# A change to a kernel

A Trainium2 kernel in raw Bass. Each change is traced through the code before it is run; then its result is given, and at the end why.

## The inputs

From the reference program:

~~~python
kernel_name = 'mk_macaron_d1_jaxref_r8_ec3ba4'
_drawn_inputs = setup_inputs
def setup_inputs(seed: int=0):
    np.random.seed(seed)
    _w = jnp.asarray
    def _L0_attn_setup():
        import jax, jax.numpy as jnp
        import numpy as np
        DIM = 128
        NUM_HEADS = 16
        HEAD_DIM = DIM // NUM_HEADS
        ROPE_BASE = 10000.0
        def rope_cos_sin(seq_len, dim):
            inv_freq = 1.0 / ROPE_BASE ** (jnp.arange(0, dim, 2, dtype=jnp.float32) / dim)
            t = jnp.arange(seq_len, dtype=jnp.float32)
            freqs = t[:, None] * inv_freq[None, :]
            emb = jnp.concatenate([freqs, freqs], axis=-1)
            return (jnp.cos(emb), jnp.sin(emb))
        def apply_rotary(x, cos, sin):
            x1 = x[..., ::2]
            x2 = x[..., 1::2]
            x_rot = jnp.stack((-x2, x1), axis=-1).reshape(x.shape)
            return x * cos + x_rot * sin
        key = jax.random.key(seed)
        ks = jax.random.split(key, 5)
        B, L, C = (4, 256, DIM)
        s = 1.0 / np.sqrt(C)
        return {'x': jax.random.normal(ks[0], (B, L, C), dtype=jnp.float32), 'qkv_w': jax.random.normal(ks[1], (3 * C, C), dtype=jnp.float32) * s, 'qkv_b': jax.random.normal(ks[2], (3 * C,), dtype=jnp.float32) * 0.02, 'proj_w': jax.random.normal(ks[3], (C, C), dtype=jnp.float32) * s, 'proj_b': jax.random.normal(ks[4], (C,), dtype=jnp.float32) * 0.02}
    _L0_attn_in = _L0_attn_setup()
    def _L0_ffn_setup():
        import jax, jax.numpy as jnp
        import numpy as np
        DIM = 128
        HIDDEN = 384
        SCALE = 1.0 / 127.0
        def _dequant(w_int, dtype):
            return w_int.astype(dtype) * jnp.asarray(SCALE, dtype)
        key = jax.random.key(seed)
        k_x, k_g, k_u, k_d = jax.random.split(key, 4)
        x = jax.random.normal(k_x, (4, 256, DIM), dtype=jnp.float32)
        w_gate = jax.random.randint(k_g, (HIDDEN, DIM), -127, 128, dtype=jnp.int32)
        w_up = jax.random.randint(k_u, (HIDDEN, DIM), -127, 128, dtype=jnp.int32)
        w_down = jax.random.randint(k_d, (DIM, HIDDEN), -127, 128, dtype=jnp.int32)
        return {'x': x, 'w_gate': w_gate, 'w_up': w_up, 'w_down': w_down}
    _L0_ffn_in = _L0_ffn_setup()
    _d = {'L0_attn_x': _L0_attn_in['x'], 'L0_attn_qkv_w': _L0_attn_in['qkv_w'], 'L0_attn_qkv_b': _L0_attn_in['qkv_b'], 'L0_attn_proj_w': _L0_attn_in['proj_w'], 'L0_attn_proj_b': _L0_attn_in['proj_b'], 'L0_ffn_w_gate': _L0_ffn_in['w_gate'], 'L0_ffn_w_up': _L0_ffn_in['w_up'], 'L0_ffn_w_down': _L0_ffn_in['w_down']}
    _x0 = _d['L0_attn_x']
    _d['L0_attn_x'] = jax.random.normal(jax.random.fold_in(jax.random.key(seed), 1), (16, 512, 128), dtype=_x0.dtype)
    del _x0
    return _d
def setup_inputs(seed=0):
    import zlib
    import numpy as np
    out = dict(_drawn_inputs(seed))
    spreads = {}
    factors = {'L0_attn_qkv_w': 8.0, 'L0_attn_qkv_b': 8.0, 'L0_attn_proj_w': 8.0, 'L0_attn_proj_b': 200.0}
    for name, (base, spread) in spreads.items():
        noise = np.random.default_rng([zlib.crc32(name.encode()), seed]).standard_normal(out[name].shape)
        drawn = base * np.exp(spread * noise) if base else spread * noise
        out[name] = jnp.asarray(drawn.astype(out[name].dtype))
    for name, factor in factors.items():
        out[name] = (out[name] * factor).astype(out[name].dtype)
    return out
~~~

## The kernel

This version passes the check below. Parts that the changes do not touch are left out, as marked.

~~~python
from contextlib import ExitStack
import concourse.bass as bass
from concourse import mybir
F32 = mybir.dt.float32
F32R = mybir.dt.float32r
I32 = mybir.dt.int32
ALU = mybir.AluOpType
ACT = mybir.ActivationFunctionType
AX_X = mybir.AxisListType.X
P = 128
B, L, C = 16, 512, 128
H, D = 16, 8
T = L // P
HID = 384
J = HID // P
GROUPS = H // 4
STRIP = 32
PARTS = 4
MAX_ROW = PARTS - 1
TILES = 4 * T
LEAD = 9
SLOTS = B * GROUPS
EPS = 1e-5
W_SCALE = 1.0 / 127.0
Q_SCALE = float(D) ** -0.5
N_DENSE = 3
EVERY_SLOT = {1: ["pv_0"], 4: ["pv_1"], 7: ["pv_2", "negMax"], 9: ["maxT"], 10: ["pv_3", "maxRows"],
              11: ["oCopy"], 12: ["oT"], 13: ["vAug"], 14: ["oDiv"]}
BY_GROUP = [
    {0: ["load", "down1_0"], 1: ["down1_1"], 2: ["down1_2"], 3: ["down1_3"], 4: ["ffn1"], 5: ["stats2_0"],
     6: ["stats2_1"], 7: ["aggr2", "norm2"], 14: ["xT2"], 15: ["qkv_0"]},
    {1: ["qkv_1"], 2: ["qkv_2"], 3: ["qkv_3"], 4: ["rope"], 5: ["attnT"], 6: ["proj"], 8: ["attnAdd"],
     9: ["stats3_0"], 10: ["stats3_1"], 11: ["aggr3", "norm3", "res"]},
    {0: ["kT"], 1: ["kSplit"], 2: ["qT"], 3: ["qSplit", "place", "xT3"], 4: ["gate2_0"], 5: ["silu2_0", "stats1_0"], 6: ["up2_0"],
     7: ["hid2_0", "gate2_1", "stats1_1"], 8: ["silu2_1", "up2_1", "aggr1", "norm1"], 9: ["hid2_1"], 10: ["gate2_2"],
     11: ["silu2_2", "up2_2"], 12: ["hid2_2"], 13: ["down2_0"], 15: ["down2_1"]},
    {0: ["down2_2"], 2: ["down2_3"], 3: ["ffn2", "store"], 5: ["xT1"], 6: ["gate1_0"], 7: ["silu1_0"], 8: ["up1_0"],
     9: ["hid1_0", "gate1_1"], 10: ["silu1_1", "up1_1"], 11: ["hid1_1"], 12: ["gate1_2"], 13: ["silu1_2", "up1_2"],
     14: ["hid1_2"]},
]
TWO_AHEAD = ("load", "stats1", "aggr1", "norm1", "xT1", "gate1", "silu1", "up1", "hid1")
ONE_AHEAD = ("down1", "ffn1", "stats2", "aggr2", "norm2", "res", "xT2", "qkv", "rope",
             "kT", "kSplit", "qT", "qSplit", "place")
def steps(b):
    out = []
    def exists(slot):
        return 0 <= slot < SLOTS
    for g in range(GROUPS):
        s = GROUPS * b + g
        for i in range(TILES):
            if exists(s):
                out.append(("exp", g, i))
            for what in BY_GROUP[g].get(i, []):
                kind = what.split("_")[0]
                ahead = 2 if kind in TWO_AHEAD else 1 if kind in ONE_AHEAD else -1
                if 0 <= b + ahead < B:
                    out.append((what,))
            if exists(s + (i + LEAD) // TILES + 1):
                out.append(("max", g, i + LEAD))
            for what in EVERY_SLOT.get(i, []):
                if exists(s - 1 if what in ("pv_0", "pv_1", "pv_2", "pv_3", "oCopy", "oT", "oDiv") else s + 1):
                    out.append((what, g))
    return out
DENSE_USERS = ("maxT", "oT", "xT1", "xT2", "xT3", "kT", "qT", "attnT", "proj", "down1_0", "down2_0",
               "qkv_0", "qkv_1", "qkv_2", "qkv_3") + tuple(
                   f"{k}{f}_{j}" for k in ("gate", "up") for f in (1, 2) for j in range(J))
SPLITS = ("xT1", "xT3", "kT", "qT")
FIRST, LAST = 1, 12
def number_uses():
    use, gate, stat, split = {}, {}, {}, {}
    for b in range(-2, B + 1):
        for st in steps(b):
            for table, member in ((use, st[0] in DENSE_USERS), (gate, st[0].startswith("gate")),
                                  (stat, st[0].startswith("aggr")), (split, st[0] in SPLITS)):
                if member:
                    table[st, b] = len(table)
    return use, gate, stat, split
class Batch:
    def __init__(self, first, turn=None):
        self.first, self.turn = first, turn
    def value(self, per_batch, plus):
        v = per_batch * self.first + plus
        return v if self.turn is None else self.turn * (2 * per_batch) + v
    def counted(self, table, key, per=1, plus=0):
        v = table[key, self.first]
        if self.turn is None:
            return v // per + plus
        grow = table[key, self.first + 2] - v
        assert grow % per == 0 and grow == table[key, self.first + 4] - table[key, self.first + 2]
        return self.turn * (grow // per) + (v // per + plus)
def macaron_layer(nc, x, qkv_w, qkv_b, proj_w, proj_b, w_gate, w_up, w_down, rope_cos, rope_sin, out):
    USE, GATE, STAT, SPLIT = number_uses()
    with ExitStack() as ctx:
        def sb(name, shape, dt=F32):
            return ctx.enter_context(nc.sbuf_tensor(name, shape, dt))
        def ps(name):
            return ctx.enter_context(nc.psum_tensor(name, [P, L], F32))
        def sem(name):
            return ctx.enter_context(nc.semaphore(name))
# ... lines 100 to 108 left out
        w_hi = {k: sb(f"w_{k}_hi", [P, HID], F32R) for k in ("gate", "up")}
        w_lo = {k: sb(f"w_{k}_lo", [P, HID], F32R) for k in ("gate", "up")}
# ... lines 111 to 116 left out
        x_in = [sb(f"x_in{k}", [P, T, C]) for k in range(2)]
        x_ffn1 = sb("x_ffn1", [P, T, C])
        x_res = [sb(f"x_res{k}", [P, T, C]) for k in range(2)]
        x_attn = sb("x_attn", [P, T, C])
        y_out = sb("y_out", [P, T, C])
# ... lines 122 to 132 left out
        qkv = [sb(f"qkv{k}", [P, T, 3 * C]) for k in range(2)]
# ... lines 134 to 142 left out
        oT = sb("oT", [P, L])
        recip = [sb(f"recip{k}", [P, T, 4]) for k in range(2)]
        attn = [sb(f"attn{k}", [P, T, C]) for k in range(2)]
        attnT = sb("attnT", [P, L])
# ... lines 147 to 149 left out
        dense_ps = [ps(f"dense_ps{k}") for k in range(N_DENSE)]
# ... lines 151 to 160 left out
        x_loaded = [sem(f"x_loaded{k}") for k in range(2)]
        stored = sem("stored")
        dense_ready = sem("dense_ready")
        dense_read = [sem(f"dense_read{k}") for k in range(N_DENSE)]
# ... lines 165 to 167 left out
        stats_ready = [sem(f"stats_ready{k}") for k in range(3)]
        var_ready = sem("var_ready")
        rstd_ready = [sem(f"rstd_ready{k}") for k in range(3)]
        hat_ready = [sem(f"hat_ready{k}") for k in range(3)]
        res_ready = sem("res_ready")
        rope_part = sem("rope_part")
        rot_ready = sem("rot_ready")
        bias_v = sem("bias_v")
        placed = [sem(f"placed{g}") for g in range(GROUPS)]
# ... lines 177 to 188 left out
        SET_ONCE = 11
        PLACE_DMAS = 7
        def wait(eng, s, value):
            if not (isinstance(value, int) and value <= 0):
                eng.wait_ge(s, value)
        def settle(eng):
            eng.sem_inc(passed, 1)
        def wait_dense(eng, st, b):
            wait(eng, dense_ready, b.counted(USE, st, plus=1))
        def bank(st, b):
            return USE[st, b.first] % N_DENSE
        def wait_read(eng, st, b):
            wait(eng, dense_read[bank(st, b)], b.counted(USE, st, per=N_DENSE, plus=1))
        def slot(b, g):
            return Batch(b.first + g // GROUPS, b.turn), g % GROUPS
        def max_tile(b, st):
            return *slot(b, st[1] + 1 + st[2] // TILES), st[2] % TILES
        def head_strip(hs):
            return slice(STRIP * hs, STRIP * (hs + 1))
        def tile(t):
            return slice(t * P, (t + 1) * P)
        def flat(t):
            return t[:].rearrange("p t c -> p (t c)")
        def program(run, eng):
            for b in range(-2, FIRST):
                for st in steps(b):
                    run(st, Batch(b))
            with eng.Fori(0, (LAST - FIRST + 1) // 2) as turn:
                for b in (FIRST, FIRST + 1):
                    for st in steps(b):
                        run(st, Batch(b, turn))
            for b in range(LAST + 1, B + 1):
                for st in steps(b):
                    run(st, Batch(b))
        x_d = x.rearrange("b (p t) c -> b p t c", t=T)
        out_d = out.rearrange("b (p t) c -> b p t c", t=T)
        block = ctx.enter_context(nc.Block())
        @block.sync
        def _(sp):
            def move(dst, src):
                return sp.dma_start(dst.bitcast(F32), src.bitcast(F32))
# ... lines 230 to 242 left out
            sp.dma_start(sin_t[:], rope_sin.rearrange("(p t) d -> p t d", t=T)).then_inc(tables_in, 16)
            sp.wait_ge(set_once, SET_ONCE)
            for n in range(2):
                move(operand["k"][n][MAX_ROW:P:16, :, :], ones[:].unsqueeze(1).broadcast_to([8, GROUPS, L])).then_inc(ones_placed, 16)
            def run(st, b):
                what = st[0]
                if what == "load":
                    if b.turn is None and b.first < 0:
                        return
                    wait(sp, hat_ready[1], b.value(1, 1))
                    n = b.first % 2
                    sp.dma_start(x_in[n][:], x_d[b.value(1, 2)]).then_inc(x_loaded[n], 16)
                elif what == "store":
                    wait_read(sp, ("down2_0",), b)
                    sp.dma_start(out_d[b.value(1, -1)], y_out[:]).then_inc(stored, 16)
                elif what == "place":
                    n = (b.first + 1) % 2
                    wait_read(sp, ("qT",), b)
                    for g in range(GROUPS):
                        for k, parts in (("q", (hi, hi, lo)), ("k", (hi, lo, hi))):
                            for part, src in enumerate(parts):
                                move(operand[k][n][part:P:PARTS, g, :], src[k][head_strip(g), :]).then_inc(placed[g], 16)
                        move(operand["q"][n][MAX_ROW:P:16, g, :], zeros[:]).then_inc(placed[g], 16)
            program(run, sp)
            sp.wait_ge(stored, 16 * B)
        @block.gpsimd
        def _(pool):
# ... lines 270 to 276 left out
            for n in range(2):
                nc.gpsimd.memset(operand["k"][n][:].bitcast(F32), 0.0).then_inc(set_once, 1)
                nc.gpsimd.memset(operand["q"][n][:].bitcast(F32), 0.0).then_inc(set_once, 1)
                nc.gpsimd.memset(v_aug[n][:, :, :, D:D + 1], 1.0).then_inc(set_once, 1)
                nc.gpsimd.memset(v_aug[n][:, :, :, D + 1:STRIP], 0.0).then_inc(set_once, 1)
            pool.wait_ge(set_once, SET_ONCE)
            pool.wait_ge(tables_in, 16 * 4)
            pool.wait_ge(dequantized, 2)
            def rope_steps(b):
                done = [0]
                def link(ins):
                    done[0] += 1
                    ins.then_inc(rope_part, 1)
                def linked():
                    pool.wait_ge(rope_part, b.value(4, 4 + done[0]))
                wait_read(pool, ("qkv_3",), b)
                buf = qkv[(b.first + 1) % 2]
                qk = buf[:, :, 0:2 * C]
                link(nc.gpsimd.tensor_tensor(qk, qk, b_qkv[:, 0:2 * C].unsqueeze(1).broadcast_to([P, T, 2 * C]), ALU.add))
                linked()
                src = qk.rearrange("p t (h d) -> p t h d", d=D)
                ra = rot_a[:].rearrange("p t (h d) -> p t h d", d=D)
                rb = rot_b[:].rearrange("p t (h d) -> p t h d", d=D)
                link(nc.gpsimd.tensor_tensor(ra, src, cos_t[:].unsqueeze(2).broadcast_to([P, T, 2 * H, D]), ALU.mult))
                for e in range(2):
                    link(nc.gpsimd.tensor_tensor(
                        rb[:, :, :, e::2], src[:, :, :, 1 - e::2],
                        sin_t[:, :, e::2].unsqueeze(2).broadcast_to([P, T, 2 * H, D // 2]), ALU.mult))
                linked()
                nc.gpsimd.tensor_tensor(rot_a[:], rot_a[:], rot_b[:], ALU.add).then_inc(rot_ready, 1)
                v = buf[:, :, 2 * C:3 * C]
                nc.gpsimd.tensor_tensor(v, v, b_qkv[:, 2 * C:3 * C].unsqueeze(1).broadcast_to([P, T, C]),
                                        ALU.add).then_inc(bias_v, 1)
            def run(st, b):
                what = st[0]
                if what.startswith("aggr"):
                    n = int(what[-1]) - 1
                    pool.wait_ge(stats_ready[n], b.value(1, (3, 2, 0)[n]))
                    settle(pool)
                    nc.gpsimd.tensor_scalar(var_eps[n][:], mean_var[n][:, :, 1], EPS, None, ALU.add).then_inc(var_ready, 1)
                    pool.wait_ge(var_ready, b.counted(STAT, st, plus=1))
                    nc.gpsimd.tensor_tensor(rstd[n][:], var_eps[n][:], minus_half[:], ALU.pow).then_inc(rstd_ready[n], 1)
                elif what.startswith("norm"):
                    n = int(what[-1]) - 1
                    src = (x_in[b.first % 2], x_ffn1, x_attn)[n]
                    pool.wait_ge(rstd_ready[n], b.value(1, (3, 2, 0)[n]))
                    settle(pool)
                    for t in range(T):
                        ins = nc.gpsimd.tensor_scalar(x_hat[n][:, t, :], src[:, t, :], mean_var[n][:, t, 0:1],
                                                      rstd[n][:, t:t + 1], ALU.subtract, ALU.mult)
                    ins.then_inc(hat_ready[n], 1)
                elif what == "res":
                    if b.first > 0:
                        wait_read(pool, ("proj",), b)
                    nc.gpsimd.tensor_tensor(x_res[(b.first + 1) % 2][:], x_ffn1[:],
                                            b_proj[:].unsqueeze(1).broadcast_to([P, T, C]),
                                            ALU.add).then_inc(res_ready, 1)
                elif what == "rope":
                    rope_steps(b)
                elif what == "vAug":
                    nb, ng = slot(b, st[1] + 1)
                    pool.wait_ge(bias_v, nb.value(1, 1))
                    wait(pool, pv_done, nb.value(GROUPS, ng - 1))
                    settle(pool)
                    v = qkv[nb.first % 2][:, :, 2 * C + 4 * D * ng:2 * C + 4 * D * (ng + 1)]
                    nc.gpsimd.tensor_copy(v_aug[ng % 2][:, :, :, 0:D],
                                          v.rearrange("p t (h d) -> p t h d", d=D)).then_inc(v_ready, 1)
            program(run, pool)
        @block.scalar
        def _(act):
# ... lines 347 to 353 left out
            def take(dst, st, b):
                wait_dense(act, st, b)
                k = bank(st, b)
                nc.scalar.copy(dst, dense_ps[k][:]).then_inc(dense_read[k], 1)
            def run(st, b):
                what = st[0]
                if what == "exp":
                    g, i = st[1:]
                    if i == 0:
                        wait(act, pv_done, b.value(GROUPS, g - 1))
                    wait(act, expscore_ready, b.value(GROUPS * TILES, TILES * g + i + 1))
                    nc.scalar.activation(probs[g % 2][:, i // T, i % T, :], exp_ps[i % 2][:], ACT.Exp).then_inc(exp_done, 1)
                elif what in SPLITS:
                    wait_dense(act, st, b)
                    if what in ("kT", "qT"):
                        wait(act, placed[GROUPS - 1], b.value(16 * PLACE_DMAS, 16 * PLACE_DMAS))
                    dst = xT_hi[int(what[-1])] if what[0] == "x" else hi[what[0]]
                    nc.scalar.copy(dst[:], dense_ps[bank(st, b)][:]).then_inc(hi_ready, 1)
                elif what == "xT2":
                    take(xT_2[:], st, b)
                elif what == "attnT":
                    take(attnT[:], st, b)
                elif what.startswith("qkv"):
                    wait_dense(act, st, b)
                    k = bank(st, b)
                    nc.scalar.copy(qkv[(b.first + 1) % 2][:, int(what[-1]), :], dense_ps[k][:, 0:3 * C]).then_inc(dense_read[k], 1)
                elif what == "maxT":
                    nb, ng = slot(b, st[1] + 1)
                    wait_dense(act, st, b)
                    wait(act, maxrows_placed[ng % 2], nb.value(32, 16 * (ng // 2)))
                    k = bank(st, b)
                    nc.scalar.copy(max_rows[ng % 2][:], dense_ps[k][0:8, :]).then_inc(dense_read[k], 1)
                elif what == "maxRows":
                    nb, ng = slot(b, st[1] + 1)
                    wait_read(act, ("maxT", st[1]), b)
                    act.dma_start(operand["q"][nb.first % 2][MAX_ROW:P:16, ng, :].bitcast(F32),
                                  max_rows[ng % 2][:].bitcast(F32)).then_inc(maxrows_placed[ng % 2], 16)
                elif what == "oCopy":
                    pb, pg = slot(b, st[1] - 1)
                    wait(act, pv_done, pb.value(GROUPS, pg + 1))
                    if (("oT", pg), pb.first) in USE:
                        wait_dense(act, ("oT", pg), pb)
                    nc.scalar.copy(oT[:], pv_ps[:]).then_inc(o_copied, 1)
                elif what.startswith("gate"):
                    wait_dense(act, st, b)
                    n, j = int(what[4]) - 1, int(what[-1])
                    if b.turn is not None:
                        wait_read(act, (f"gate{2 - n}_{j}",), Batch(b.first - n, b.turn))
                    elif GATE[st, b.first] >= J:
                        (last, lb), = [key for key, at in GATE.items() if at == GATE[st, b.first] - J]
                        wait_read(act, last, Batch(lb))
                    nc.scalar.activation(tanh[:, j, :], dense_ps[bank(st, b)][:], ACT.Tanh, scale=0.5).then_inc(tanh_ready, 1)
            program(run, act)
        @block.vector
        def _(dve):
# ... lines 409 to 417 left out
            def split_lo(dst, high, st, b):
                wait(dve, hi_ready, b.counted(SPLIT, st, plus=1))
                k = bank(st, b)
                nc.vector.tensor_tensor(dst[:], dense_ps[k][:], high[:].bitcast(F32), ALU.subtract).then_inc(dense_read[k], 1)
            def run(st, b):
                what = st[0]
                ahead = (b.first + 1) % 2
                k = bank(st, b) if what in DENSE_USERS else None
                if what == "max":
                    nb, ng, v = max_tile(b, st)
                    wait(dve, maxscore_ready, nb.value(GROUPS * TILES, TILES * ng + v + 1))
                    nc.vector.tensor_reduce(neg_max[ng % 2][:, v % T, v // T:v // T + 1], max_ps[v % 2][:],
                                            AX_X, ALU.max, negate=True).then_inc(max_done, 1)
                elif what == "negMax":
# ... lines 432 to 435 left out
                    nc.vector.tensor_copy(parts[:, :, :, 0].bitcast(F32R), m).then_inc(negmax_hi, 1)
                    wait(dve, negmax_hi, nb.value(GROUPS, ng + 1))
                    nc.vector.tensor_tensor(parts[:, :, :, 1].bitcast(F32R), m, parts[:, :, :, 0],
                                            ALU.subtract).then_inc(negmax_ready, 1)
                elif what == "oDiv":
                    pb, pg = slot(b, st[1] - 1)
                    st = ("oT", st[1])
                    k = bank(st, b)
                    o = dense_ps[k][:].rearrange("p (t h r) -> p t h r", t=T, r=STRIP)
                    wait_dense(dve, st, b)
                    nc.vector.reciprocal(recip[pg % 2][:], o[:, :, :, D]).then_inc(recip_done, 1)
                    wait(dve, recip_done, pb.value(GROUPS, pg + 1))
# ... lines 448 to 460 left out
                elif what.startswith("hid"):
# ... lines 462 to 465 left out
                    nc.vector.tensor_tensor(hid[:, int(what[-1]), :], silu[n % 2][:], dense_ps[k][:],
                                            ALU.mult).then_inc(dense_read[k], 1)
                elif what.startswith("stats"):
                    n, half = int(what[5]) - 1, int(what[-1])
                    src = (x_in[b.first % 2], x_ffn1, x_attn)[n]
                    if half:
                        pass
                    elif n == 0:
                        wait(dve, x_loaded[b.first % 2], b.value(8, 32 if b.first % 2 == 0 else 24))
                    else:
                        wait_read(dve, (("down1_0",), ("proj",))[n - 1], b)
                    for t in (2 * half, 2 * half + 1):
                        nc.vector.bn_stats(stats[n][:, t, :], src[:, t, :]).then_inc(stats_part, 1)
                elif what.startswith("aggr"):
                    n = int(what[-1]) - 1
# ... lines 481 to 485 left out
                elif what == "ffn1":
                    st = ("down1_0",)
                    k = bank(st, b)
                    wait_dense(dve, st, b)
                    wait(dve, res_ready, b.value(1, 1))
                    nc.vector.tensor_tensor(flat(x_ffn1), dense_ps[k][:], flat(x_in[ahead]), ALU.add).then_inc(dense_read[k], 1)
                elif what == "attnAdd":
                    st = ("proj",)
                    k = bank(st, b)
                    wait_dense(dve, st, b)
                    wait(dve, res_ready, b.value(1, 0))
                    nc.vector.tensor_tensor(flat(x_attn), dense_ps[k][:], flat(x_res[ahead]), ALU.add).then_inc(dense_read[k], 1)
                elif what == "ffn2":
                    st = ("down2_0",)
                    k = bank(st, b)
                    wait_dense(dve, st, b)
                    wait(dve, stored, b.value(16, -16))
                    nc.vector.tensor_tensor(flat(y_out), dense_ps[k][:], flat(x_attn), ALU.add).then_inc(dense_read[k], 1)
            program(run, dve)
        @block.tensor
        def _(pe):
# ... lines 507 to 518 left out
            def transposes(st, b, src):
                k = bank(st, b)
                for t in range(T):
                    ins = nc.tensor.transpose(dense_ps[k][:, tile(t)], src(t), ident[:])
                ins.then_inc(dense_ready, 1)
            def run(st, b):
                what = st[0]
                ahead = (b.first + 1) % 2
                if what in DENSE_USERS:
                    k = bank(st, b)
                    wait(pe, dense_read[k], b.counted(USE, st, per=N_DENSE))
                if what == "exp":
                    g, i = st[1:]
# ... lines 532 to 565 left out
                    if t == T - 1:
                        ins.then_inc(pv_done, 1)
                elif what == "oT":
                    pb, pg = slot(b, st[1] - 1)
                    wait(pe, o_copied, pb.value(GROUPS, pg + 1))
                    transposes(st, b, lambda t: oT[:, tile(t)])
                elif what in ("kT", "qT"):
                    pe.wait_ge(rot_ready, b.value(1, 2))
                    at = 0 if what == "qT" else C
                    transposes(st, b, lambda t: rot_a[:, t, at:at + C])
                elif what in ("xT1", "xT2", "xT3"):
                    n = int(what[-1]) - 1
                    pe.wait_ge(hat_ready[n], b.value(1, (3, 2, 0)[n]))
                    transposes(st, b, lambda t: x_hat[n][:, t, :])
                elif what.startswith(("gate", "up")):
                    n, j = {"1": 1, "2": 3}[what[-3]], int(what[-1])
                    w = what[:-3]
                    if j == 0 and w == "gate":
                        wait_read(pe, (f"xT{n}",), b)
                    for m, (a, c) in enumerate(((w_hi, xT_hi), (w_hi, xT_lo), (w_lo, xT_hi))):
                        ins = nc.tensor.matmul(dense_ps[k][:], a[w][:, tile(j)], c[n][:], start=(m == 0), stop=(m == 2))
                    ins.then_inc(dense_ready, 1)
                elif what.startswith("down"):
                    t = int(what[-1])
                    first = (what[:-1] + "0",)
                    k = bank(first, b)
                    if t == 0:
                        wait_read(pe, (f"up{what[4]}_{J - 1}",), Batch(b.first - 1, b.turn) if what[4] == "1" else b)
                    for j in range(J):
                        ins = nc.tensor.matmul(dense_ps[k][:, tile(t)], hid[:, j, tile(t)], w_downT[:, j, :],
                                               start=(j == 0), stop=(j == J - 1))
                    if t == T - 1:
                        ins.then_inc(dense_ready, 1)
                elif what.startswith("qkv"):
                    if what == "qkv_0":
                        wait_read(pe, ("xT2",), b)
                    nc.tensor.matmul(dense_ps[k][:, 0:3 * C], xT_2[:, tile(int(what[-1]))], w_qkvT[:],
                                     start=True, stop=True).then_inc(dense_ready, 1)
                elif what == "attnT":
                    wait_read(pe, ("oT", 0), b)
                    transposes(st, b, lambda t: attn[ahead][:, t, :])
                elif what == "proj":
                    wait_read(pe, ("attnT",), b)
                    for t in range(T):
                        ins = nc.tensor.matmul(dense_ps[k][:, tile(t)], attnT[:, tile(t)], w_projT[:],
# ... lines 611 to 613 left out
_INS = ["L0_attn_x", "L0_attn_qkv_w", "L0_attn_qkv_b", "L0_attn_proj_w", "L0_attn_proj_b",
        "L0_ffn_w_gate", "L0_ffn_w_up", "L0_ffn_w_down"]
def rope_tables():
    import numpy as np
    inv_freq = (np.float32(1.0) / np.float32(10000.0) ** (np.arange(0, D, 2, dtype=np.float32) / np.float32(D))).astype(np.float32)
    freqs = np.arange(L, dtype=np.float32)[:, None] * inv_freq[None, :]
    angle = np.concatenate([freqs, freqs], axis=-1).astype(np.float64)
    sign = np.where(np.arange(D) % 2 == 0, -1.0, 1.0)
    return np.cos(angle).astype(np.float32), (np.sin(angle) * sign).astype(np.float32)
def kernel(**inputs):
# ... lines 624 to 629 left out
    args = [nc.dram_tensor(name, a.shape, mybir.dt.from_np(a.dtype), kind="ExternalInput").ap()
            for name, a in arrays.items()]
    out = nc.dram_tensor("out", (B, L, C), F32, kind="ExternalOutput").ap()
# ... lines 633 to 636 left out
~~~

## The check

Each version is built for the chip and then run in the instruction-level simulator with its race detector on. The run must end, and the outputs must be finite and agree with the reference within bounds. A version can fail by a data race, a semaphore race, a deadlock, NaN or inf, wrong values, a read of memory that it has not written, or a refusal by the build. The simulator fills memory that was never written with NaN and refuses most reads of bytes that still belong to an earlier tile.

## Change 1, to the kernel above

~~~diff
--- before.py
+++ after.py
@@ -24,23 +24,27 @@
 W_SCALE = 1.0 / 127.0
 Q_SCALE = float(D) ** -0.5
 N_DENSE = 3
-EVERY_SLOT = {1: ["pv_0"], 4: ["pv_1"], 7: ["pv_2", "negMax"], 9: ["maxT"], 10: ["pv_3", "maxRows"],
-              11: ["oCopy"], 12: ["oT"], 13: ["vAug"], 14: ["oDiv"]}
+EVERY_SLOT = {0: ["oT"], 2: ["pv_0", "oDiv"], 6: ["pv_1", "negMax"], 8: ["maxT"], 9: ["maxRows"],
+              10: ["pv_2"], 12: ["vAug"], 14: ["pv_3"], 15: ["oCopy"]}
 BY_GROUP = [
-    {0: ["load", "down1_0"], 1: ["down1_1"], 2: ["down1_2"], 3: ["down1_3"], 4: ["ffn1"], 5: ["stats2_0"],
-     6: ["stats2_1"], 7: ["aggr2", "norm2"], 14: ["xT2"], 15: ["qkv_0"]},
-    {1: ["qkv_1"], 2: ["qkv_2"], 3: ["qkv_3"], 4: ["rope"], 5: ["attnT"], 6: ["proj"], 8: ["attnAdd"],
-     9: ["stats3_0"], 10: ["stats3_1"], 11: ["aggr3", "norm3", "res"]},
-    {0: ["kT"], 1: ["kSplit"], 2: ["qT"], 3: ["qSplit", "place", "xT3"], 4: ["gate2_0"], 5: ["silu2_0", "stats1_0"], 6: ["up2_0"],
-     7: ["hid2_0", "gate2_1", "stats1_1"], 8: ["silu2_1", "up2_1", "aggr1", "norm1"], 9: ["hid2_1"], 10: ["gate2_2"],
-     11: ["silu2_2", "up2_2"], 12: ["hid2_2"], 13: ["down2_0"], 15: ["down2_1"]},
-    {0: ["down2_2"], 2: ["down2_3"], 3: ["ffn2", "store"], 5: ["xT1"], 6: ["gate1_0"], 7: ["silu1_0"], 8: ["up1_0"],
-     9: ["hid1_0", "gate1_1"], 10: ["silu1_1", "up1_1"], 11: ["hid1_1"], 12: ["gate1_2"], 13: ["silu1_2", "up1_2"],
-     14: ["hid1_2"]},
+    {0: ["load", "gate2_0"], 1: ["aggr2", "norm2"], 2: ["silu2_0"], 3: ["up2_0"], 4: ["hid2_0", "gate2_1"],
+     5: ["silu2_1"], 6: ["up2_1"], 7: ["hid2_1"], 8: ["gate2_2"], 9: ["silu2_2", "xT2"], 10: ["up2_2"], 11: ["hid2_2"],
+     12: ["qkv_0"], 13: ["qkv_1"], 15: ["qkv_2"]},
+    {0: ["qkv_3"], 1: ["rope"], 3: ["down2_0"], 5: ["down2_1"], 7: ["down2_2"], 9: ["down2_3"], 11: ["ffn2", "store", "attnT"],
+     13: ["proj", "kT"], 15: ["kSplit", "qT"]},
+    {0: ["attnAdd"], 1: ["qSplit", "place"], 2: ["stats3_0"], 3: ["stats3_1"], 4: ["aggr3", "norm3", "res", "xT1"],
+     6: ["gate1_0"], 7: ["silu1_0"], 9: ["up1_0"], 10: ["hid1_0"], 12: ["xT3"], 13: ["gate1_1"], 14: ["silu1_1"],
+     15: ["up1_1", "stats1_0"]},
+    {0: ["hid1_1"], 1: ["stats1_1"], 3: ["aggr1", "norm1", "gate1_2"], 4: ["silu1_2"], 5: ["up1_2"], 6: ["hid1_2"], 7: ["down1_0"],
+     8: ["down1_1"], 11: ["down1_2"], 12: ["down1_3"], 13: ["ffn1"], 14: ["stats2_0"], 15: ["stats2_1"]},
 ]
-TWO_AHEAD = ("load", "stats1", "aggr1", "norm1", "xT1", "gate1", "silu1", "up1", "hid1")
-ONE_AHEAD = ("down1", "ffn1", "stats2", "aggr2", "norm2", "res", "xT2", "qkv", "rope",
-             "kT", "kSplit", "qT", "qSplit", "place")
+AHEAD = {"load": 3, "stats1": 3, "aggr1": 3, "norm1": 3,
+         "xT1": 2, "gate1": 2, "silu1": 2, "up1": 2, "hid1": 2, "down1": 2, "ffn1": 2, "stats2": 2,
+         "aggr2": 1, "norm2": 1, "xT2": 1, "qkv": 1, "rope": 1, "kT": 1, "kSplit": 1, "qT": 1, "qSplit": 1,
+         "place": 1, "res": 1,
+         "attnT": -1, "proj": -1, "attnAdd": -1, "stats3": -1, "aggr3": -1, "norm3": -1, "xT3": -1,
+         "gate2": -2, "silu2": -2, "up2": -2, "hid2": -2, "down2": -2, "ffn2": -2, "store": -2}
+SLOT_AHEAD = {"maxT": 1, "maxRows": 1, "negMax": 1, "vAug": 1, "pv": -1, "oCopy": -1, "oT": -2, "oDiv": -2}
 def steps(b):
     out = []
     def exists(slot):
@@ -51,24 +55,24 @@
             if exists(s):
                 out.append(("exp", g, i))
             for what in BY_GROUP[g].get(i, []):
-                kind = what.split("_")[0]
-                ahead = 2 if kind in TWO_AHEAD else 1 if kind in ONE_AHEAD else -1
-                if 0 <= b + ahead < B:
+                if 0 <= b + AHEAD[what.split("_")[0]] < B:
                     out.append((what,))
             if exists(s + (i + LEAD) // TILES + 1):
                 out.append(("max", g, i + LEAD))
             for what in EVERY_SLOT.get(i, []):
-                if exists(s - 1 if what in ("pv_0", "pv_1", "pv_2", "pv_3", "oCopy", "oT", "oDiv") else s + 1):
+                if exists(s + SLOT_AHEAD[what.split("_")[0]]):
                     out.append((what, g))
     return out
+ORDER = steps(B // 2)
 DENSE_USERS = ("maxT", "oT", "xT1", "xT2", "xT3", "kT", "qT", "attnT", "proj", "down1_0", "down2_0",
                "qkv_0", "qkv_1", "qkv_2", "qkv_3") + tuple(
                    f"{k}{f}_{j}" for k in ("gate", "up") for f in (1, 2) for j in range(J))
 SPLITS = ("xT1", "xT3", "kT", "qT")
-FIRST, LAST = 1, 12
+BATCHES = range(-max(AHEAD.values()), B - min(AHEAD.values()))
+FIRST, LAST = 2, 11
 def number_uses():
     use, gate, stat, split = {}, {}, {}, {}
-    for b in range(-2, B + 1):
+    for b in BATCHES:
         for st in steps(b):
             for table, member in ((use, st[0] in DENSE_USERS), (gate, st[0].startswith("gate")),
                                   (stat, st[0].startswith("aggr")), (split, st[0] in SPLITS)):
@@ -199,6 +203,10 @@
             return USE[st, b.first] % N_DENSE
         def wait_read(eng, st, b):
             wait(eng, dense_read[bank(st, b)], b.counted(USE, st, per=N_DENSE, plus=1))
+        def work(st, b):
+            return Batch(b.first + AHEAD.get(st[0].split("_")[0], 0), b.turn)
+        def since(st, b, earlier):
+            return b if ORDER.index(earlier) < ORDER.index(st) else Batch(b.first - 1, b.turn)
         def slot(b, g):
             return Batch(b.first + g // GROUPS, b.turn), g % GROUPS
         def max_tile(b, st):
@@ -210,14 +218,14 @@
         def flat(t):
             return t[:].rearrange("p t c -> p (t c)")
         def program(run, eng):
-            for b in range(-2, FIRST):
+            for b in range(BATCHES[0], FIRST):
                 for st in steps(b):
                     run(st, Batch(b))
             with eng.Fori(0, (LAST - FIRST + 1) // 2) as turn:
                 for b in (FIRST, FIRST + 1):
                     for st in steps(b):
                         run(st, Batch(b, turn))
-            for b in range(LAST + 1, B + 1):
+            for b in range(LAST + 1, BATCHES[-1] + 1):
                 for st in steps(b):
                     run(st, Batch(b))
         x_d = x.rearrange("b (p t) c -> b p t c", t=T)
@@ -246,17 +254,18 @@
                 move(operand["k"][n][MAX_ROW:P:16, :, :], ones[:].unsqueeze(1).broadcast_to([8, GROUPS, L])).then_inc(ones_placed, 16)
             def run(st, b):
                 what = st[0]
+                wb = work(st, b)
                 if what == "load":
-                    if b.turn is None and b.first < 0:
+                    if wb.turn is None and wb.first < 2:
                         return
-                    wait(sp, hat_ready[1], b.value(1, 1))
-                    n = b.first % 2
-                    sp.dma_start(x_in[n][:], x_d[b.value(1, 2)]).then_inc(x_loaded[n], 16)
+                    sp.wait_ge(hat_ready[1], wb.value(1, -1))
+                    n = wb.first % 2
+                    sp.dma_start(x_in[n][:], x_d[wb.value(1, 0)]).then_inc(x_loaded[n], 16)
                 elif what == "store":
                     wait_read(sp, ("down2_0",), b)
-                    sp.dma_start(out_d[b.value(1, -1)], y_out[:]).then_inc(stored, 16)
+                    sp.dma_start(out_d[wb.value(1, 0)], y_out[:]).then_inc(stored, 16)
                 elif what == "place":
-                    n = (b.first + 1) % 2
+                    n = wb.first % 2
                     wait_read(sp, ("qT",), b)
                     for g in range(GROUPS):
                         for k, parts in (("q", (hi, hi, lo)), ("k", (hi, lo, hi))):
@@ -282,15 +291,15 @@
             pool.wait_ge(set_once, SET_ONCE)
             pool.wait_ge(tables_in, 16 * 4)
             pool.wait_ge(dequantized, 2)
-            def rope_steps(b):
+            def rope_steps(b, wb):
                 done = [0]
                 def link(ins):
                     done[0] += 1
                     ins.then_inc(rope_part, 1)
                 def linked():
-                    pool.wait_ge(rope_part, b.value(4, 4 + done[0]))
+                    pool.wait_ge(rope_part, wb.value(4, done[0]))
                 wait_read(pool, ("qkv_3",), b)
-                buf = qkv[(b.first + 1) % 2]
+                buf = qkv[wb.first % 2]
                 qk = buf[:, :, 0:2 * C]
                 link(nc.gpsimd.tensor_tensor(qk, qk, b_qkv[:, 0:2 * C].unsqueeze(1).broadcast_to([P, T, 2 * C]), ALU.add))
                 linked()
@@ -309,30 +318,31 @@
                                         ALU.add).then_inc(bias_v, 1)
             def run(st, b):
                 what = st[0]
+                wb = work(st, b)
                 if what.startswith("aggr"):
                     n = int(what[-1]) - 1
-                    pool.wait_ge(stats_ready[n], b.value(1, (3, 2, 0)[n]))
+                    pool.wait_ge(stats_ready[n], wb.value(1, 1))
                     settle(pool)
                     nc.gpsimd.tensor_scalar(var_eps[n][:], mean_var[n][:, :, 1], EPS, None, ALU.add).then_inc(var_ready, 1)
                     pool.wait_ge(var_ready, b.counted(STAT, st, plus=1))
                     nc.gpsimd.tensor_tensor(rstd[n][:], var_eps[n][:], minus_half[:], ALU.pow).then_inc(rstd_ready[n], 1)
                 elif what.startswith("norm"):
                     n = int(what[-1]) - 1
-                    src = (x_in[b.first % 2], x_ffn1, x_attn)[n]
-                    pool.wait_ge(rstd_ready[n], b.value(1, (3, 2, 0)[n]))
+                    src = (x_in[wb.first % 2], x_ffn1, x_attn)[n]
+                    pool.wait_ge(rstd_ready[n], wb.value(1, 1))
                     settle(pool)
                     for t in range(T):
                         ins = nc.gpsimd.tensor_scalar(x_hat[n][:, t, :], src[:, t, :], mean_var[n][:, t, 0:1],
                                                       rstd[n][:, t:t + 1], ALU.subtract, ALU.mult)
                     ins.then_inc(hat_ready[n], 1)
                 elif what == "res":
-                    if b.first > 0:
-                        wait_read(pool, ("proj",), b)
-                    nc.gpsimd.tensor_tensor(x_res[(b.first + 1) % 2][:], x_ffn1[:],
+                    if wb.first >= 2:
+                        wait_read(pool, ("proj",), since(st, b, ("proj",)))
+                    nc.gpsimd.tensor_tensor(x_res[wb.first % 2][:], x_ffn1[:],
                                             b_proj[:].unsqueeze(1).broadcast_to([P, T, C]),
                                             ALU.add).then_inc(res_ready, 1)
                 elif what == "rope":
-                    rope_steps(b)
+                    rope_steps(b, wb)
                 elif what == "vAug":
                     nb, ng = slot(b, st[1] + 1)
                     pool.wait_ge(bias_v, nb.value(1, 1))
@@ -357,6 +367,7 @@
                 nc.scalar.copy(dst, dense_ps[k][:]).then_inc(dense_read[k], 1)
             def run(st, b):
                 what = st[0]
+                wb = work(st, b)
                 if what == "exp":
                     g, i = st[1:]
                     if i == 0:
@@ -366,7 +377,7 @@
                 elif what in SPLITS:
                     wait_dense(act, st, b)
                     if what in ("kT", "qT"):
-                        wait(act, placed[GROUPS - 1], b.value(16 * PLACE_DMAS, 16 * PLACE_DMAS))
+                        wait(act, placed[GROUPS - 1], wb.value(16 * PLACE_DMAS, 0))
                     dst = xT_hi[int(what[-1])] if what[0] == "x" else hi[what[0]]
                     nc.scalar.copy(dst[:], dense_ps[bank(st, b)][:]).then_inc(hi_ready, 1)
                 elif what == "xT2":
@@ -376,7 +387,7 @@
                 elif what.startswith("qkv"):
                     wait_dense(act, st, b)
                     k = bank(st, b)
-                    nc.scalar.copy(qkv[(b.first + 1) % 2][:, int(what[-1]), :], dense_ps[k][:, 0:3 * C]).then_inc(dense_read[k], 1)
+                    nc.scalar.copy(qkv[wb.first % 2][:, int(what[-1]), :], dense_ps[k][:, 0:3 * C]).then_inc(dense_read[k], 1)
                 elif what == "maxT":
                     nb, ng = slot(b, st[1] + 1)
                     wait_dense(act, st, b)
@@ -391,14 +402,15 @@
                 elif what == "oCopy":
                     pb, pg = slot(b, st[1] - 1)
                     wait(act, pv_done, pb.value(GROUPS, pg + 1))
-                    if (("oT", pg), pb.first) in USE:
-                        wait_dense(act, ("oT", pg), pb)
+                    if (("oT", st[1]), b.first) in USE:
+                        wait_dense(act, ("oT", st[1]), b)
                     nc.scalar.copy(oT[:], pv_ps[:]).then_inc(o_copied, 1)
                 elif what.startswith("gate"):
                     wait_dense(act, st, b)
                     n, j = int(what[4]) - 1, int(what[-1])
                     if b.turn is not None:
-                        wait_read(act, (f"gate{2 - n}_{j}",), Batch(b.first - n, b.turn))
+                        last = (f"gate{2 - n}_{j}",)
+                        wait_read(act, last, since(st, b, last))
                     elif GATE[st, b.first] >= J:
                         (last, lb), = [key for key, at in GATE.items() if at == GATE[st, b.first] - J]
                         wait_read(act, last, Batch(lb))
@@ -421,7 +433,7 @@
                 nc.vector.tensor_tensor(dst[:], dense_ps[k][:], high[:].bitcast(F32), ALU.subtract).then_inc(dense_read[k], 1)
             def run(st, b):
                 what = st[0]
-                ahead = (b.first + 1) % 2
+                wb = work(st, b)
                 k = bank(st, b) if what in DENSE_USERS else None
                 if what == "max":
                     nb, ng, v = max_tile(b, st)
@@ -438,7 +450,7 @@
                     nc.vector.tensor_tensor(parts[:, :, :, 1].bitcast(F32R), m, parts[:, :, :, 0],
                                             ALU.subtract).then_inc(negmax_ready, 1)
                 elif what == "oDiv":
-                    pb, pg = slot(b, st[1] - 1)
+                    pb, pg = slot(b, st[1] - 2)
                     st = ("oT", st[1])
                     k = bank(st, b)
                     o = dense_ps[k][:].rearrange("p (t h r) -> p t h r", t=T, r=STRIP)
@@ -467,11 +479,11 @@
                                             ALU.mult).then_inc(dense_read[k], 1)
                 elif what.startswith("stats"):
                     n, half = int(what[5]) - 1, int(what[-1])
-                    src = (x_in[b.first % 2], x_ffn1, x_attn)[n]
+                    src = (x_in[wb.first % 2], x_ffn1, x_attn)[n]
                     if half:
                         pass
                     elif n == 0:
-                        wait(dve, x_loaded[b.first % 2], b.value(8, 32 if b.first % 2 == 0 else 24))
+                        wait(dve, x_loaded[wb.first % 2], wb.value(8, 16 if wb.first % 2 == 0 else 8))
                     else:
                         wait_read(dve, (("down1_0",), ("proj",))[n - 1], b)
                     for t in (2 * half, 2 * half + 1):
@@ -487,19 +499,19 @@
                     st = ("down1_0",)
                     k = bank(st, b)
                     wait_dense(dve, st, b)
-                    wait(dve, res_ready, b.value(1, 1))
-                    nc.vector.tensor_tensor(flat(x_ffn1), dense_ps[k][:], flat(x_in[ahead]), ALU.add).then_inc(dense_read[k], 1)
+                    wait(dve, res_ready, wb.value(1, 0))
+                    nc.vector.tensor_tensor(flat(x_ffn1), dense_ps[k][:], flat(x_in[wb.first % 2]), ALU.add).then_inc(dense_read[k], 1)
                 elif what == "attnAdd":
                     st = ("proj",)
                     k = bank(st, b)
                     wait_dense(dve, st, b)
-                    wait(dve, res_ready, b.value(1, 0))
-                    nc.vector.tensor_tensor(flat(x_attn), dense_ps[k][:], flat(x_res[ahead]), ALU.add).then_inc(dense_read[k], 1)
+                    wait(dve, res_ready, wb.value(1, 1))
+                    nc.vector.tensor_tensor(flat(x_attn), dense_ps[k][:], flat(x_res[wb.first % 2]), ALU.add).then_inc(dense_read[k], 1)
                 elif what == "ffn2":
                     st = ("down2_0",)
                     k = bank(st, b)
                     wait_dense(dve, st, b)
-                    wait(dve, stored, b.value(16, -16))
+                    wait(dve, stored, wb.value(16, 0))
                     nc.vector.tensor_tensor(flat(y_out), dense_ps[k][:], flat(x_attn), ALU.add).then_inc(dense_read[k], 1)
             program(run, dve)
         @block.tensor
@@ -523,7 +535,7 @@
                 ins.then_inc(dense_ready, 1)
             def run(st, b):
                 what = st[0]
-                ahead = (b.first + 1) % 2
+                wb = work(st, b)
                 if what in DENSE_USERS:
                     k = bank(st, b)
                     wait(pe, dense_read[k], b.counted(USE, st, per=N_DENSE))
@@ -566,22 +578,22 @@
                     if t == T - 1:
                         ins.then_inc(pv_done, 1)
                 elif what == "oT":
-                    pb, pg = slot(b, st[1] - 1)
+                    pb, pg = slot(b, st[1] - 2)
                     wait(pe, o_copied, pb.value(GROUPS, pg + 1))
                     transposes(st, b, lambda t: oT[:, tile(t)])
                 elif what in ("kT", "qT"):
-                    pe.wait_ge(rot_ready, b.value(1, 2))
+                    pe.wait_ge(rot_ready, wb.value(1, 1))
                     at = 0 if what == "qT" else C
                     transposes(st, b, lambda t: rot_a[:, t, at:at + C])
                 elif what in ("xT1", "xT2", "xT3"):
                     n = int(what[-1]) - 1
-                    pe.wait_ge(hat_ready[n], b.value(1, (3, 2, 0)[n]))
+                    pe.wait_ge(hat_ready[n], wb.value(1, 1))
                     transposes(st, b, lambda t: x_hat[n][:, t, :])
                 elif what.startswith(("gate", "up")):
                     n, j = {"1": 1, "2": 3}[what[-3]], int(what[-1])
                     w = what[:-3]
                     if j == 0 and w == "gate":
-                        wait_read(pe, (f"xT{n}",), b)
+                        wait_read(pe, (f"xT{n}",), since(st, b, (f"xT{n}",)))
                     for m, (a, c) in enumerate(((w_hi, xT_hi), (w_hi, xT_lo), (w_lo, xT_hi))):
                         ins = nc.tensor.matmul(dense_ps[k][:], a[w][:, tile(j)], c[n][:], start=(m == 0), stop=(m == 2))
                     ins.then_inc(dense_ready, 1)
@@ -590,7 +602,8 @@
                     first = (what[:-1] + "0",)
                     k = bank(first, b)
                     if t == 0:
-                        wait_read(pe, (f"up{what[4]}_{J - 1}",), Batch(b.first - 1, b.turn) if what[4] == "1" else b)
+                        up = (f"up{what[4]}_{J - 1}",)
+                        wait_read(pe, up, since(st, b, up))
                     for j in range(J):
                         ins = nc.tensor.matmul(dense_ps[k][:, tile(t)], hid[:, j, tile(t)], w_downT[:, j, :],
                                                start=(j == 0), stop=(j == J - 1))
@@ -602,8 +615,8 @@
                     nc.tensor.matmul(dense_ps[k][:, 0:3 * C], xT_2[:, tile(int(what[-1]))], w_qkvT[:],
                                      start=True, stop=True).then_inc(dense_ready, 1)
                 elif what == "attnT":
-                    wait_read(pe, ("oT", 0), b)
-                    transposes(st, b, lambda t: attn[ahead][:, t, :])
+                    wait_read(pe, ("oT", 1), b)
+                    transposes(st, b, lambda t: attn[wb.first % 2][:, t, :])
                 elif what == "proj":
                     wait_read(pe, ("attnT",), b)
                     for t in range(T):
~~~

### Trace

1. Hunks in order, no judgement.
- `EVERY_SLOT`, `BY_GROUP`, `AHEAD`, `SLOT_AHEAD`: a new order; `load`/`stats1`/`norm1` run 3 ahead, FFN1 2 ahead, FFN2 2 behind, `oT`/`oDiv` 2 slots behind.
- `steps`, `ORDER`, `BATCHES` = -3..17, `FIRST, LAST = 2, 11`: 5 loop turns.
- `work`, `since`: the batch a step works on; the iteration of an earlier step.
- SP: `load`, `store`, `place` indices and waits.
- Pool: `rope_part`, `stats_ready`, `rstd_ready`, the `res` wait, buffer parity.
- Act: the `placed` wait, `qkv` parity, the `oCopy` wait, the tanh wait.
- DVE: `oDiv` slot, `x_loaded`, `res_ready`, `stored`.
- PE: `o_copied`, `rot_ready`, `hat_ready`, `xT`/`up` waits, `attnT`.

2. Dense uses in a steady iteration, indexed: g0 gate2_0 0, oT 1, up2_0 2, gate2_1 3, up2_1 4, gate2_2 5, maxT 6, xT2 7, up2_2 8, qkv 9,10,11. g1 qkv_3 12, oT 13, down2 14, maxT 15, attnT 16, proj 17, kT 18, qT 19. g2 oT 20, xT1 21, gate1_0 22, maxT 23, up1_0 24, xT3 25, gate1_1 26, up1_1 27. g3 oT 28, gate1_2 29, up1_2 30, down1 31, maxT 32. That is 33 per batch and 66 per turn; 66 % 3 = 0, so banks stay static and the `counted` assertion on `per=N_DENSE` holds.

3. Can PE block on a bank whose reader comes later? Use u waits for the reader of u-3. Tight cases: proj 17 (i13) needs ffn2 (i11). oT 20 (g2 i0) needs `attnAdd`, first on DVE at g2 i0 and fed by proj at g1 i13. up2_2 (i10) needs silu2_2 (i9). xT1 21 needs kSplit (g1 i15). up1_2 30 (i5) needs hid1_1 (g3 i0). The next oT 34 (g0 i0) needs ffn1 (g3 i13). down1 31 (i7) needs oDiv (g3 i2). None loops back to a later PE step. The prologue and epilogue omit uses, which only puts u-3 farther back.

4. `since` in the loop: gate2_0 sits before xT3 in `ORDER`, giving `Batch(b.first - 1)`, so first = 1. xT3 exists at b=1 (work batch 0), and from index 25 of b=1 everything dense is present, so grow is 66 for 1 to 3 and 3 to 5. gate1_j at b=1 likewise. down1_0 (g3 i7) follows up1_2 (i5), and down2_0 (g1 i3) follows up2_2 (g0 i10): same b. Both waits name the proper iteration. In the peeled code, gates start at b=-2 with three per batch, so GATE-J has the same j.

5. `x_in`: load at b brings batch b+3 over batch b+1. Its wait is `hat_ready[1]` >= b+2, meaning norm2(b+1) finished, in g0 i1 of b. norm2 follows stats2(b+1), which follows ffn1(b+1) at b-1, the last reader. For b=-1 the value is 1, norm2(0). The `wb.first < 2` return skips batches 0 and 1, the same two the old test skipped. `x_loaded`: batch 0 gives 16, 2 gives 32, 1 gives 16, 3 gives 32; each equals the increments made. SP stalling on norm2 blocks nothing that norm2 needs.

6. `x_ffn1`: ffn1(b+2) waits `res_ready` >= b+2, which is res(b+1) in g2 i4, after norm2(b+1) on Pool. Covered. `x_res`: res(b+1) writes the parity of b-1 and waits for the read of proj in the same b, incremented by attnAdd(b-1). At b=1 proj exists, matching `wb.first >= 2`. attnAdd waits `res_ready` >= b, res(b-1).

7. `x_attn` is single. Could attnAdd(b-1) at g2 i0 overwrite data that norm3(b-2) or ffn2(b-2) reads? ffn2(b-2) is at g1 i11 of b, earlier on DVE, and reads finished down2, whose PE chain passes xT3(b-2) and its `hat_ready[2]` wait. Norm3 is therefore finished. `stored` >= 16(b-2) covers `y_out`.

8. `x_hat[0]`: norm1(b+3) at g3 i3 against xT1(b+2) at g2 i4. Pool waits for stats of b+3, which DVE issues after its split of xT1(b+2). Ordered. The stats order stays 3,1,2 and the aggr order 3,1,2 cyclically, so cumulative counts are not interleaved; the DVE aggr wait itself is left out.

9. `hid`: FFN2 writes g0 i4..11 and PE reads to g1 i9; FFN1 writes from g2 i10 after up1_0, behind those reads on PE. FFN1 is read to g3 i12 and hid2_0 follows up2_0 of the next iteration. TensorE matmuls complete in program order, as the Trainium skill's TensorE page states, so those semaphores cover the reads.

10. `v_aug`: vAug at i12 of slot s writes the buffer pv(s-1) reads until i14. Race or deadlock? It waits `pv_done` >= s, so it stalls Pool until PE's i14. Does PE need Pool between? At g1 i13 kT needs rope (g1 i1), at g2 i12 xT3 needs norm3 (g2 i4); both precede vAug on Pool. Neither race nor cycle.

11. `oT`: oCopy at i15 of slot s writes slot s-1's data after `pv_done` >= s, and waits dense_ready of the same position's oT, which transposed s-2 at i0. PE at slot s+1 i0 waits `o_copied` >= s. Slot g-2 at g=0 gives batch b-1, group 2: right. oDiv uses the same slot. attnT(b-1) at g1 i11 waits for the read of `("oT", 1)`, slot (b-1,3), divided at g1 i2. The attn parity is that of b-1. The pv_0 wait for the copy is left out.

12. negMax at i6: max positions 0..6 carry tiles 9..15 of slot s+1, and max precedes EVERY_SLOT within i6. All 16 maxima exist. maxT i8 and maxRows i9 keep their order.

13. kT act copy at g1 i13 overwrites `hi` read by placement DMAs of batch b. The wait is 112(b+1) on `placed[3]` only. Groups 0..2 have another chain too: PE's max for (b,3) begins at g1 i7 and those of groups 0..2 earlier, so their scores consumed the placed operands before kT. The exact PE waits on `placed` are left out, but the order relative to kT is preserved. place(b+1) is g2 i1, max of (b+1,0) starts g2 i7.

14. `qkv`: act writes batch b+1 from g0 i12 over b-1. The last reader, vAug (b-1,3), feeds pv_0 at g0 i2, ahead of qkv_0 on PE. `rot_a`: rope(b+1) follows qkv_3, after qT(b) on PE. `rope_part` 4(b+1)+done equals the old 4b+4+done; `rot_ready` is unchanged in value.

15. Ends: b=16 has oT of slots 62 and 63 in g0, g1 and attnT(15); b=17 has gate2..store(15). `stored` reaches 256. Removed `ahead` in DVE and PE: printed uses are all replaced; lines left out cannot be checked.

16. Forecast: no fault found. The riskiest new access is vAug's write two steps before pv_3, closed by `wait(pool, pv_done, nb.value(GROUPS, ng - 1))`; next is load over `x_in`, closed by the `hat_ready[1]` wait. Remaining doubt lies in the omitted DVE aggr and PE lines. The version should pass.

Verdict before the run: it passes the check (chance of passing: 86 in 100).

### Result

The version deadlocked.

~~~text
DeadlockException: Deadlock detected!
simulate(): machine quiescent with 42 timeline(s) still parked — deadlock:
  core 0 I-1145: parked on SemWait { wait: SyncWait { sync_type: semaphore, id: 113, ant_name: Some("dense_ready"), wait_mode: sem_ge_imm, wait_value: Some(45), wait_reg: None }, receive_overhead_ns: 4 }
  core 0 I-129: parked on SemWait { wait: SyncWait { sync_type: semaphore, id: 128, ant_name: Some("hat_ready1"), wait_mode: sem_ge_imm, wait_value: Some(3), wait_reg: None }, receive_overhead_ns: 0 }
  core 0 I-3338: parked on SemWait { wait: SyncWait { sync_type: semaphore, id: 139, ant_name: Some("maxscore_ready"), wait_mode: sem_ge_imm, wait_value: Some(85), wait_reg: None }, receive_overhead_ns: 7 }
  core 0 I-493: parked on SemWait { wait: SyncWait { sync_type: semaphore, id: 147, ant_name: Some("pv_done"), wait_mode: sem_ge_imm, wait_value: Some(3), wait_reg: None }, receive_overhead_ns: 8 }
  core 0 I-5970: parked on SemWait { wait: SyncWait { sync_type: semaphore, id: 146, ant_name: Some("exp_done"), wait_mode: sem_ge_imm, wait_value: Some(58), wait_reg: None }, receive_overhead_ns: 29 }
[cut]
~~~

## Trying a fix

`dense_ready` >= 45 belongs to scalar: counting uses from b=-2, `maxT` of b=0, g=3 is use 44, `down1_0` use 43. A down step counts as a use at tile 0, but tensor increments `dense_ready` only at tile 3. The change put `down1_0` to `down1_3` at i=7, 8, 11, 12 around `maxT` at i=8, so `maxT` raises the count to 44 only. Scalar stalls before `exp` 9; `exp_done` stays at 57. Tensor, likely at score 11, waits for 58 and never reaches `down1_3`. Vector's 85, Pool's `pv_done` 3 and sync's `hat_ready1` 3 follow; the message is cut. Uses must finish in numbered order, or `ffn1` could also pass on another step's increment. `down2`, i=3 to 9 in g=1, has the same slip. Reordering mends both without changing counts.

~~~diff
--- before.py
+++ after.py
@@ -31,11 +31,11 @@
      5: ["silu2_1"], 6: ["up2_1"], 7: ["hid2_1"], 8: ["gate2_2"], 9: ["silu2_2", "xT2"], 10: ["up2_2"], 11: ["hid2_2"],
      12: ["qkv_0"], 13: ["qkv_1"], 15: ["qkv_2"]},
-    {0: ["qkv_3"], 1: ["rope"], 3: ["down2_0"], 5: ["down2_1"], 7: ["down2_2"], 9: ["down2_3"], 11: ["ffn2", "store", "attnT"],
+    {0: ["qkv_3"], 1: ["rope"], 3: ["down2_0"], 5: ["down2_1"], 6: ["down2_2"], 7: ["down2_3"], 11: ["ffn2", "store", "attnT"],
      13: ["proj", "kT"], 15: ["kSplit", "qT"]},
     {0: ["attnAdd"], 1: ["qSplit", "place"], 2: ["stats3_0"], 3: ["stats3_1"], 4: ["aggr3", "norm3", "res", "xT1"],
      6: ["gate1_0"], 7: ["silu1_0"], 9: ["up1_0"], 10: ["hid1_0"], 12: ["xT3"], 13: ["gate1_1"], 14: ["silu1_1"],
      15: ["up1_1", "stats1_0"]},
-    {0: ["hid1_1"], 1: ["stats1_1"], 3: ["aggr1", "norm1", "gate1_2"], 4: ["silu1_2"], 5: ["up1_2"], 6: ["hid1_2"], 7: ["down1_0"],
-     8: ["down1_1"], 11: ["down1_2"], 12: ["down1_3"], 13: ["ffn1"], 14: ["stats2_0"], 15: ["stats2_1"]},
+    {0: ["hid1_1"], 1: ["stats1_1"], 3: ["aggr1", "norm1", "gate1_2"], 4: ["silu1_2"], 5: ["up1_2"], 6: ["hid1_2"], 9: ["down1_0"],
+     10: ["down1_1"], 11: ["down1_2"], 12: ["down1_3"], 13: ["ffn1"], 14: ["stats2_0"], 15: ["stats2_1"]},
 ]
 AHEAD = {"load": 3, "stats1": 3, "aggr1": 3, "norm1": 3,
~~~

`down2` now ends at i=7 before `maxT`, and `down1` starts at i=9 after it, so each increment comes in the order of `USE`. The batch keeps 33 uses. In g=3 `maxT` becomes 31 and `down1` 32; their banks' previous readers, `oDiv` at i=2 and the gate reader, come earlier, and the next `up2_0` needs `ffn1` from i=13. The remaining risk is a fault in left-out waits or in later iterations that the deadlock hid. Chance of passing: 83 in 100.

The patched version failed with a data race.

~~~text
RaceCondition: Single-core race (core 0)
WRITE(x_attn) without proper synchronization with prior op READ(x_attn) which is DVE instruction #1955, but this WRITE is only synchronized with DVE instructions through #1954.
Prior Instruction I-5346 : DVE TensorTensor wait:S[stored]>=224 out=[dt.float32@y_out_set:[[512, 128], [1, 512]]] in=[dt.float32@dense_ps1_set:[[512, 128], [1, 512]], dt.float32@x_attn_set:[[512, 128], [1, 512]]] op=AluOpType.add  update:S[dense_read1]++1
Current Instruction I-5349 : DVE TensorTensor wait:S[res_ready]>=16 out=[dt.float32@x_attn_set:[[512, 128], [1, 512]]] in=[dt.float32@dense_ps0_set:[[512, 128], [1, 512]], dt.float32@x_res1_set:[[512, 128], [1, 512]]] op=AluOpType.add  update:S[dense_read0]++1
~~~

### A second try, on top of the first

The first cure held: the deadlock is gone, and a fault it hid now shows. `stored` >= 224 is 16 * 14, so the prior instruction is `ffn2` of batch 14 in iteration 16; the current one, `res_ready` >= 16, is `attnAdd` of batch 15 there. It overwrites the single `x_attn` without waiting for that read. In steady state `down2_0` and `proj` are three uses apart, so the tensor engine's bank wait orders `proj`, hence `attnAdd`, after `ffn2`. Iteration 16 has no `maxT`, leaving `down2_0`, `attnT`, `proj`: two apart, banks 1 and 0. The change set this off by placing `ffn2` in the iteration of the next `attnAdd`. The repair tried here makes `attnAdd` wait for `ffn2`'s own increment, wherever `down2_0` exists; iteration 1 has none. Iteration 15 keeps the third use.

~~~diff
--- before.py
+++ after.py
@@ -507,4 +507,6 @@
                     wait_dense(dve, st, b)
                     wait(dve, res_ready, wb.value(1, 1))
+                    if (("down2_0",), b.first) in USE:
+                        wait_read(dve, ("down2_0",), b)
                     nc.vector.tensor_tensor(flat(x_attn), dense_ps[k][:], flat(x_res[wb.first % 2]), ALU.add).then_inc(dense_read[k], 1)
                 elif what == "ffn2":
~~~

`ffn2` precedes `attnAdd` in the vector program, so the wait cannot form a cycle, and it counts the exact read named in the message. Later increments on that bank follow the tensor engine's own wait for the same count, so no semaphore race should arise. In iteration 17 the next `ffn2` follows `stored` >= 240, and the gates keep their tanh waits. A fault in left-out lines during the last two iterations remains possible. Chance of passing: 88 in 100.

The patched version passed the check.

The run confirms that both patches together pass; the patched version was not run on a chip. The moves cure the deadlock. They also mend a count that is too low at b=-1, where `maxT` could supply the 23 that `ffn1` awaits. Whether `ffn1` could have passed early there rests on left-out lines: DVE first waits for the maximum score of position 12, which PE seems to issue after `down1_3`. They give up part of the new spread of the down tiles. The added wait cures the race in iteration 16 and is redundant in iterations 2 to 15. "without changing counts": the total stays 33, but `maxT` and `down1_0` swap theirs. Score 11 rests on left-out lines.

## Why change 1 failed

The deadlock rule comes from two printed lines: `b.counted(USE, st, plus=1)` numbers a down projection at its first tile, and `if t == T - 1` lets PE signal it at its last. Before the change no dense user was placed between those tiles. A chip would hang too: ScalarE's queue is strict FIFO by the Trainium skill's PSUM page, and these are real semaphore waits.

The second run adds a rule about `x_attn`: the race detector does not take the order in which DVE issues two instructions for a wait, so under this check a write to it needs a chain of semaphores from the last read, or an explicit drain between the two. That chain ran through the rotation of banks and held only where `proj` came at least three dense uses after the down projection. Before the change, `ffn2` ran in group 3 and the next `attnAdd` in group 1 of the following iteration, with at least three dense uses between `down2_0` and `proj`, even at the end of the run.

The trace in hindsight. Step 3 went wrong. It checked only PE's `wait(pe, dense_read[k], ...)` and never the readers' side, `wait_dense`, and so took it that increments come in `USE` order. Step 2 had already written the warning down: down2 14 then maxT 15, and down1 31 then maxT 32. The positions in the diff, 8 for `maxT` against 9 and 12 for the last down tiles, show that `maxT` is signalled first. Step 12 saw maxT at 8 and checked only its order with maxRows.

In the first kernel down1 ran at positions 0 to 3 of group 0, and down2 from 13 of group 2 to 2 of group 3. `maxT` at 9 and `oT` at 12 fell outside both spans, as did every other dense user.

For the race, step 7 rested the end of `ffn2`'s read on "earlier on DVE". Step 3 held the real chain, "proj 17 (i13) needs ffn2 (i11)", and then wrote that the epilogue "only puts u-3 farther back". That is harmless for a deadlock, but it takes an ordering away: in iteration 16 `proj` waits for the read of `oT` instead. The patched version names the read of `down2_0` itself.

To carry over. When a schedule change moves steps around an operation that takes its number at its first part but increments at its last, recount the shared semaphore in increment order for every step now inside that span. Too high a wait can hang, and too low a one can pass early. Where a buffer's reuse is ordered only through a rotation of banks, recount the rotation in the first and last iterations, where steps are missing, or wait for the read itself.
